# Start-up of the attention stage: first two units' normalisation shared over three engines, with finer-grained waits for the transposed parts and first scores

A Trainium2 kernel in raw Bass, reviewed for correctness before it was run.

## The reference

~~~python
import numpy as np
import jax
import jax.numpy as jnp
def _softmax(x, axis=-1):
    return jax.nn.softmax(x, axis=axis)
def _gelu(x):
    return jax.nn.gelu(x, approximate=True)
def _silu(x):
    return jax.nn.silu(x)
def _sigmoid(x):
    return jax.nn.sigmoid(x)
def _layernorm(x, axis=-1, eps=1e-05):
    m = jnp.mean(x, axis=axis, keepdims=True)
    v = jnp.var(x, axis=axis, keepdims=True)
    return (x - m) / jnp.sqrt(v + eps)
def _scatter_add(tgt, idx, src, axis=0):
    return tgt.at[idx].add(src)
def _segment_sum(src, seg, n):
    return jax.ops.segment_sum(src, seg, n)
kernel_name = 'mk_seq_preln_d1_jaxref_r8_7d34bc'
def setup_inputs(seed: int=0):
    np.random.seed(seed)
    _w = jnp.asarray
    def _L0_attn_setup():
        import jax, jax.numpy as jnp
        import numpy as np
        key = jax.random.key(seed)
        k1, k2, k3 = jax.random.split(key, 3)
        N, S, D = (8, 256, 128)
        x = jax.random.normal(k1, (N, S, D), dtype=jnp.float32)
        std = np.sqrt(2.0 / D).astype(np.float32)
        w_lhs = jax.random.normal(k2, (1, 1, D), dtype=jnp.float32) * std
        w_rhs = jax.random.normal(k3, (1, 1, D), dtype=jnp.float32) * std
        return {'x': x, 'w_lhs': w_lhs, 'w_rhs': w_rhs}
    _L0_attn_in = _L0_attn_setup()
    def _L0_ffn_setup():
        import math
        import jax, jax.numpy as jnp
        import numpy as np
        TOP_K = 2
        _GELU_C = math.sqrt(2.0 / math.pi)
        def gelu_new(x):
            return 0.5 * x * (1.0 + jnp.tanh(_GELU_C * (x + 0.044715 * x * x * x)))
        key = jax.random.key(seed)
        ks = jax.random.split(key, 6)
        B, T, C, E, H = (2, 256, 128, 8, 512)
        s_in = 1.0 / math.sqrt(C)
        s_hid = 1.0 / math.sqrt(H)
        return {'x': jax.random.normal(ks[0], (B, T, C), dtype=jnp.float32), 'router_w': jax.random.normal(ks[1], (E, C), dtype=jnp.float32) * s_in, 'w_fc': jax.random.normal(ks[2], (E, C, H), dtype=jnp.float32) * s_in, 'b_fc': jax.random.normal(ks[3], (E, H), dtype=jnp.float32) * 0.02, 'w_proj': jax.random.normal(ks[4], (E, H, C), dtype=jnp.float32) * s_hid, 'b_proj': jax.random.normal(ks[5], (E, C), dtype=jnp.float32) * 0.02}
    _L0_ffn_in = _L0_ffn_setup()
    _d = {'L0_attn_x': _L0_attn_in['x'], 'L0_attn_w_lhs': _L0_attn_in['w_lhs'], 'L0_attn_w_rhs': _L0_attn_in['w_rhs'], 'L0_ffn_router_w': _L0_ffn_in['router_w'], 'L0_ffn_w_fc': _L0_ffn_in['w_fc'], 'L0_ffn_b_fc': _L0_ffn_in['b_fc'], 'L0_ffn_w_proj': _L0_ffn_in['w_proj'], 'L0_ffn_b_proj': _L0_ffn_in['b_proj']}
    _x0 = _d['L0_attn_x']
    _d['L0_attn_x'] = jax.random.normal(jax.random.fold_in(jax.random.key(seed), 1), (4, 1024, 128), dtype=_x0.dtype)
    del _x0
    return _d
def reference(L0_attn_x, L0_attn_w_lhs, L0_attn_w_rhs, L0_ffn_router_w, L0_ffn_w_fc, L0_ffn_b_fc, L0_ffn_w_proj, L0_ffn_b_proj):
    def _L0_attn_ref(x, w_lhs, w_rhs):
        import jax, jax.numpy as jnp
        import numpy as np
        lhs = x * w_lhs
        rhs = x * w_rhs
        scores = jnp.einsum('nsd,ntd->nst', lhs, rhs)
        attn = jax.nn.softmax(scores, axis=2)
        return jnp.einsum('nst,ntd->nsd', attn, x)
    def _L0_ffn_ref(x, router_w, w_fc, b_fc, w_proj, b_proj):
        import math
        import jax, jax.numpy as jnp
        import numpy as np
        TOP_K = 2
        _GELU_C = math.sqrt(2.0 / math.pi)
        def gelu_new(x):
            return 0.5 * x * (1.0 + jnp.tanh(_GELU_C * (x + 0.044715 * x * x * x)))
        B, T, C = x.shape
        E = router_w.shape[0]
        N = B * T
        xf = x.reshape(N, C)
        logits = xf @ router_w.T
        probs = jax.nn.softmax(logits, axis=-1)
        topk_probs, topk_idx = jax.lax.top_k(probs, TOP_K)
        topk_probs = topk_probs / jnp.sum(topk_probs, axis=-1, keepdims=True)
        combine = jnp.zeros((N, E), dtype=x.dtype).at[jnp.arange(N)[:, None], topk_idx].add(topk_probs)
        h = gelu_new(jnp.einsum('nc,ech->neh', xf, w_fc) + b_fc)
        out = jnp.einsum('neh,ehc->nec', h, w_proj) + b_proj
        y = jnp.einsum('nec,ne->nc', out, combine)
        return y.reshape(B, T, C)
    x = L0_attn_x
    x = x + _L0_attn_ref(_layernorm(x, axis=-1), L0_attn_w_lhs, L0_attn_w_rhs)
    x = x + _L0_ffn_ref(_layernorm(x, axis=-1), L0_ffn_router_w, L0_ffn_w_fc, L0_ffn_b_fc, L0_ffn_w_proj, L0_ffn_b_proj)
    return x
_drawn_inputs = setup_inputs
def setup_inputs(seed=0):
    import zlib
    import numpy as np
    out = dict(_drawn_inputs(seed))
    spreads = {}
    factors = {'L0_ffn_b_fc': 6.116, 'L0_ffn_b_proj': 4.093}
    for name, (base, spread) in spreads.items():
        noise = np.random.default_rng([zlib.crc32(name.encode()), seed]).standard_normal(out[name].shape)
        drawn = base * np.exp(spread * noise) if base else spread * noise
        out[name] = jnp.asarray(drawn.astype(out[name].dtype))
    for name, factor in factors.items():
        out[name] = (out[name] * factor).astype(out[name].dtype)
    return out
~~~

## The kernel before

This version passed the check below.

Parts that the change does not touch are left out, as marked.

~~~python
import math
from contextlib import ExitStack
import concourse.bass as bass
from concourse import mybir
P = 128
F32 = mybir.dt.float32
F32R = mybir.dt.float32r
F16 = mybir.dt.float16
U32 = mybir.dt.uint32
I32 = mybir.dt.int32
ALU = mybir.AluOpType
ACT = mybir.ActivationFunctionType
AX_X = mybir.AxisListType.X
RMAX = bass.bass_isa.ReduceOp.max
EPS = 1e-5
TOP = 2.0 ** 14
TO_WHOLE = 1.5 * 2.0 ** 23
def preln_attention_moe(nc, x, w_lhs, w_rhs, router_wT, w_fc, b_fc, w_proj, b_proj, out):
    NT = x.shape[1]
    D = x.shape[2]
    E = router_wT.shape[1]
    HID = w_fc.shape[2]
    HC = HID // P
    B = 4
    BT = NT // B
    S = BT * P
    N = NT * P
    K = 2
    ROW = D + 4
    NUMBER, FIRST_EXPERT, GATES = D, D + 1, D + 2
    H = 2
    W = H * P
    NB = 8
    FULL = 3 * NB
    NTILES = FULL + (K * N + E * (P - 1)) // P - H * FULL
    TURNS = -(-NTILES // NB)
    NTABLE = TURNS * NB
    for n in (2, 3, 4):
        assert (K * n * S - E * (W - 1)) // W >= (n - 1) * NB
    GROUPS = [slice(0, NB), slice(NB, 2 * NB), slice(2 * NB, FULL), slice(FULL, NTABLE)]
    ORDER = list(range(2 * NB))
# ... lines 42 to 45 left out
    NH = 4
    NR = 2 * NB
    slots = nc.dram_tensor("slots", [E * N, ROW], F32, kind="Internal").ap()
    SPARE = K * N + E * W
    results = nc.dram_tensor("results", [SPARE + NTABLE * W, D], F32, kind="Internal").ap()
    assert D == P and NT % (B * 8) == 0 and E == 8
    with ExitStack() as ctx:
        def sb(name, shape, dt):
            return ctx.enter_context(nc.sbuf_tensor(name, shape, dt))
        def sem(name):
            return ctx.enter_context(nc.semaphore(name))
        TU = BT // 2
        UNITS = 2 * B
        HALF = TU * P
        AUG = D + 1 + E
        RING = 12
        assert HALF == 512 and TU == 4
        ROUNDS = [(b * BT + half * TU, b * BT + half * TU + TU) if b == B - 2 else (b * BT, (b + 1) * BT)
                  for b in range(B) for half in range(2 if b == B - 2 else 1)]
        ROUNDS_BY = [sum(stop <= (b + 1) * BT for _, stop in ROUNDS) for b in range(B)]
# ... lines 66 to 177 left out
        bank = [ctx.enter_context(nc.psum_tensor(f"bank{i}", [P, 512], F32)) for i in range(2)]
        sc_ps = ctx.enter_context(nc.psum_tensor("sc_ps", [P, 4, 512], F32))
        av_ps = ctx.enter_context(nc.psum_tensor("av_ps", [P, 2, 512], F32))
        att = av_ps[:, :, :].rearrange("p a (t c) -> p (a t) c", t=2)
        def halves(r):
            start, stop = ROUNDS[r]
            return slice(start % BT // TU, (start % BT + stop - start) // TU)
        def within(r):
            start, stop = ROUNDS[r]
            return slice(start % BT, start % BT + stop - start)
        def rank_at(r):
            start, stop = ROUNDS[r]
            n = (stop - start) // TU * (TU + 1) * E
            return bank[1][:, 0:n] if r + 1 < len(ROUNDS) else av_ps[:, 1, 256:256 + n]
        x0_in = sem("x0_in")
        x_in = [sem(f"x_in{i}") for i in range(B)]
# ... lines 194 to 198 left out
        piece_peaks = sem("piece_peaks")
        consts = sem("consts")
        busy_made = sem("busy_made")
        stats_made = sem("stats_made")
        moments_made = sem("moments_made")
        var_made = sem("var_made")
        spread_made = sem("spread_made")
        mean_turned = sem("mean_turned")
        rstd_made = sem("rstd_made")
        shift_made = sem("shift_made")
        h_made = sem("h_made")
        second_h_made = sem("second_h_made")
        h_turned = sem("h_turned")
        hThi_made = sem("hThi_made")
        qhi_made = sem("qhi_made")
        hTlo_made = sem("hTlo_made")
        qlo_made = sem("qlo_made")
        w_made = sem("w_made")
        rwhi_made = sem("rwhi_made")
        rwlo_made = sem("rwlo_made")
        hrw_made = sem("hrw_made")
        hrw_kept = sem("hrw_kept")
        xlogits_made = sem("xlogits_made")
        scored = sem("scored")
        max_made = sem("max_made")
# ... lines 224 to 282 left out
        N_CONSTS = 24 + len(GROUPS) + len(ends)
        FIRST = [(r, c) for r in range(TU) for c in range(2)]
        SECOND = [(4, 0), (5, 0), (4, 1), (6, 0), (5, 1), (7, 0), (6, 1), (7, 1)]
        BLOCKS = FIRST + SECOND
        MAXES = len(FIRST) + len(SECOND)
        EXPS = 2 * BT
        def kept(r):
            return sc_ps[:, r % TU, :]
        def block_bank(n):
            r, c = BLOCKS[n]
            if n < len(FIRST):
                return kept(r) if c == 0 else bank[r % 2][:, :]
            return bank[(r + 1) % 2][:, :] if c == 0 else kept(r)
        def exp_source(n):
            if n < BT:
                return bank[(n // 2 + 1) % 2][:, :] if n % 2 else kept(n // 2)
            return kept(n - BT) if n < BT + TU else again[:, n - BT - TU, :]
        def exp_rows(n):
            if n < BT:
                return (n // 2, TU + n // 2)[n % 2]
            return (n - TU, n - BT - TU)[n >= BT + TU]
        SCORED_WITH = {9: 2, 11: 4, 13: 6}
        SCORED = [n for n in range(MAXES) if n not in SCORED_WITH]
        SHIFTS = BT + TU
        GROUP = 4
        def route_bank(b):
            return av_ps[:, 0, :] if b == 0 else bank[1][:, :]
        def normalised(u, t):
            return (second_h_made, t + 1) if u == 1 else (h_made, TU * (u - (u > 1)) + t + 1)
        def scored_at(b, n):
            return len(SCORED) * b + SCORED.index(n) + 1
        def shifted_at(b, n):
            return SHIFTS * b + n + 1
        def attended_at(m):
            return m // GROUP + 1
        def maxed_at(b, n):
            return MAXES * b + n + 1
        def exp_at(b, n):
            return EXPS * b + n + 1
        def token_tile(u, t):
            return u * TU + t
        PIECES = BT
# ... lines 325 to 330 left out
        def make_table(eng, link, settle, group):
# ... lines 332 to 336 left out
            k_, at, e_, row, last = tile_id[:, of], tile_at[:, of], of_expert[:, of], tile_row[:, of], tile_last[:, of]
            last_row, first, end = (per_expert[:, i, :] for i in range(3))
            link(eng.tensor_tensor(count[:, :], next_slot[:, :], region[:, :], ALU.subtract))
            yield
# ... lines 341 to 429 left out
            elif not last_group:
# ... lines 431 to 435 left out
                settle()
            eng.scalar_tensor_tensor(out=tile_start[:, of], in0=e_, scalar=float(N), in1=last, op0=ALU.mult, op1=ALU.add).then_inc(table_made, 1)
        def halves_of(k):
            return H if ORDER[k] < FULL else 1
# ... lines 440 to 453 left out
        DIGIT = E.bit_length() - 1
# ... lines 455 to 482 left out
        LATE = NTILES - 5
# ... lines 484 to 486 left out
        def _(sp):
            sp.dma_start(res[:, 0:TU, :], x[:, 0:TU, :]).then_inc(x0_in, 16)
            sp.dma_start(res[:, TU:BT, :], x[:, TU:BT, :]).then_inc(x_in[0], 16)
            sp.dma_start(w_d[:, 0:1], w_lhs).then_inc(w_in, 16)
            sp.dma_start(w_d[:, 1:2], w_rhs).then_inc(w_in, 16)
            sp.dma_start(rwT[:, :], router_wT).then_inc(rw_in, 16)
            for b in range(1, B):
                sp.dma_start(res[:, b * BT:(b + 1) * BT, :], x[:, b * BT:(b + 1) * BT, :]).then_inc(x_in[b], 16)
            sp.dma_start(bfc[:, :, :], b_fc).then_inc(small_in, 16)
            sp.dma_start(bpr[:, :, :], b_proj.unsqueeze(0).to_broadcast([P, E, D])).then_inc(small_in, 16)
# ... lines 497 to 522 left out
            for u in range(2 * B):
                sp.wait_ge(added, u + 1)
                sp.dma_start(out[:, u * TU:(u + 1) * TU, :], res[:, u * TU:(u + 1) * TU, :]).then_inc(stored, 16)
            sp.wait_ge(stored, 16 * 2 * B)
        @block.gpsimd
        def _(pool):
            for m in (ident, ident16):
                pool.memset(m[:, :], 0.0).then_inc(consts, 1)
            pool.memset(minus_half[:, :], -0.5).then_inc(consts, 1)
            pool.memset(euler[:, :], math.e).then_inc(consts, 1)
            pool.iota(expert_id[:, :, :], pattern=[[0, BT], [1, E]], base=0, channel_multiplier=0,
                      allow_small_or_imprecise_dtypes=True).then_inc(consts, 1)
            pool.iota(region[:, :], pattern=[[N, E]], base=0, channel_multiplier=0,
                      allow_small_or_imprecise_dtypes=True).then_inc(consts, 1)
            pool.iota(next_slot[:, :], pattern=[[N, E]], base=0, channel_multiplier=0,
                      allow_small_or_imprecise_dtypes=True).then_inc(consts, 1)
            pool.iota(row_id[:, :], pattern=[[K, NT]], base=0, channel_multiplier=K * NT,
                      allow_small_or_imprecise_dtypes=True).then_inc(consts, 1)
            for of in GROUPS:
                pool.iota(tile_id[:, of], pattern=[[1, of.stop - of.start]], base=0, channel_multiplier=0,
                          allow_small_or_imprecise_dtypes=True).then_inc(consts, 1)
                pool.iota(tile_at[:, of], pattern=[[P if of.start == FULL else W, of.stop - of.start]], base=0, channel_multiplier=0,
                          allow_small_or_imprecise_dtypes=True).then_inc(consts, 1)
            for zeros in ends:
                pool.memset(zeros[:, 0:E], 0.0).then_inc(consts, 1)
            for a in range(NB):
                ins = pool.memset(digit[:, a:a + 1], float(E ** a))
            ins.then_inc(consts, 1)
            pool.iota(place[:, :], pattern=[[1, H]], base=0, channel_multiplier=H,
                      allow_small_or_imprecise_dtypes=True).then_inc(consts, 1)
            pool.iota(small_place[:, :], pattern=[[0, 1]], base=0, channel_multiplier=1,
                      allow_small_or_imprecise_dtypes=True).then_inc(consts, 1)
            pool.iota(spare[:, :, :], pattern=[[W, NTABLE], [1, H]], base=SPARE, channel_multiplier=H,
                      allow_small_or_imprecise_dtypes=True).then_inc(consts, 1)
            pool.memset(taken[:, :, TU:TU + 1, :], 0.0).then_inc(consts, 1)
            pool.memset(ones16[:, :], 1.0).then_inc(consts, 1)
            pool.memset(ones_r[:, :].bitcast(F32), 1.0).then_inc(consts, 1)
            pool.memset(neg_cols[:, :, :], 0.0).then_inc(consts, 1)
            pool.memset(h_aug[:, :, :, D:D + 1], 1.0).then_inc(consts, 1)
            pool.wait_ge(consts, N_CONSTS - 3)
            pool.affine_select(out=before[:, :], in_=ones16[:, :], compare_op=ALU.is_gt, fill=0.0,
                               base=0, pattern=[[1, P]], channel_multiplier=-1).then_inc(consts, 1)
            for m in (ident, ident16):
                pool.affine_select(out=m[:, :], in_=m[:, :], compare_op=ALU.not_equal, fill=1.0,
                                   base=0, pattern=[[-1, P]], channel_multiplier=1).then_inc(consts, 1)
            def scale(u):
                pool.wait_ge(moments_made, u + 1)
                if u >= 2:
                    pool.wait_ge(shift_made, u - 1)
                pool.tensor_scalar(neg_mean[:, u % 2, :], moments[:, u % 2, :, 0], -1.0, 1.0, ALU.mult, ALU.mult).then_inc(mean_turned, 1)
                pool.wait_ge(var_made, u + 1)
                if u >= 2:
                    pool.wait_ge(*normalised(u - 2, TU - 1))
                    pool.wait_ge(spread_made, u - 1)
                pool.tensor_tensor(rstd[:, u % 2, :], var_eps[:, u % 4, :], minus_half[:, 0:TU], ALU.pow).then_inc(rstd_made, 1)
                pool.wait_ge(rstd_made, u + 1)
                pool.wait_ge(mean_turned, u + 1)
                pool.tensor_tensor(shift[:, u % 2, :], neg_mean[:, u % 2, :], rstd[:, u % 2, :], ALU.mult).then_inc(shift_made, 1)
            def scale_ln2(u):
                mine = rstd2[:, (u // 2) % 2, (u % 2) * TU:(u % 2 + 1) * TU]
                pool.wait_ge(ln2_moments, u + 1)
                pool.tensor_scalar(neg_mean2[:, u % 2, :], moments2[:, u % 2, :, 0], -1.0, 1.0, ALU.mult, ALU.mult).then_inc(ln2_mean, 1)
                pool.wait_ge(ln2_var, u + 1)
                if u >= 2:
                    pool.wait_ge(h2hi_made, u - 1)
# ... lines 588 to 591 left out
                pool.wait_ge(ln2_mean, u + 1)
                pool.tensor_tensor(shift2[:, u % 2, :], neg_mean2[:, u % 2, :], mine, ALU.mult).then_inc(ln2_shift, 1)
            def low_part(i):
                raw, hi, lo = piece(i)
                pool.wait_ge(w_scaled, i + 1)
                pool.tensor_tensor(lo, raw, hi, ALU.subtract).then_inc(w_split, 1)
            def beside_sums(u):
                pool.wait_ge(inv_made, u + 1)
            EMPTY_PIECES = -(-E * H * ROW // HID)
# ... lines 601 to 606 left out
            def store_empty(half):
                pool.wait_ge(empty_made, 2)
                first = slots.rearrange("(e n) r -> e n r", e=E)[:, 0:W, :].rearrange("e (p h) r -> p e (h r)", h=H)
                of = slice(half * E // 2, (half + 1) * E // 2)
                pool.dma_start(first[:, of, :], empty[:, of, :, :].rearrange("p e h r -> p e (h r)")).then_inc(emptied, 16)
            def dispatch(b, i):
                t, k = divmod(i, K)
# ... lines 614 to 626 left out
            PACE_OWN = (11, 12, 13, 14, 15)
            PACE_MAX = (0, 2, 4)
            PACE_NEXT = (0, 1, 2, 3, 4, 5, 6, 7)
            SCATTERS = K * BT
# ... lines 631 to 634 left out
                        continue
                    pool.wait_ge(exp_made, exp_at(b + 1, n))
                    dispatch(b, i)
            def dispatch_max(b):
                for i, n in enumerate(PACE_MAX):
                    pool.wait_ge(max_made, maxed_at(b + 2, n))
                    dispatch(b, len(PACE_OWN) + i)
            def dispatch_next(b, part):
                for i, n in enumerate(PACE_NEXT):
                    if i // 4 == part:
                        pool.wait_ge(exp_made, exp_at(b + 2, n))
                        dispatch(b, len(PACE_OWN) + len(PACE_MAX) + i)
            for u in range(4):
                scale(u)
            for b in range(B):
                if b == 1:
                    low_part(2)
                if b == 2:
                    dispatch_max(b - 2)
                    dispatch_next(b - 2, 0)
                if b == B - 1:
                    dispatch_max(b - 2)
                    gate_powers(ROUNDS_BY[b - 1] - 2)
                    dispatch_next(b - 2, 0)
                if b >= 1:
# ... lines 660 to 702 left out
            LAST_SCATTERS = {6: range(0, 8), 7: range(8, SCATTERS)}
# ... lines 704 to 718 left out
        def _(act):
            def normalise(u, t):
                act.wait_ge(shift_made, u + 1)
                b = u // 2
                if b >= 2:
                    act.wait_ge(av_done, attended_at(EXPS * (b - 1) - 1))
                act.activation(h_aug[:, b % 2, (u % 2) * TU + t, 0:D], res[:, token_tile(u, t), :], ACT.Identity,
                               bias=shift[:, u % 2, t:t + 1], scale=rstd[:, u % 2, t:t + 1]).then_inc(h_made, 1)
            def high_parts(u):
                act.wait_ge(h_turned, u + 1)
                b = u // 2
                cols = slice((u % 2) * HALF, (u % 2 + 1) * HALF)
                src = bank[u % 2 if u < 2 else 0][:, :]
                act.activation(hT_hi[:, b % 2, cols], src, ACT.Copy).then_inc(hThi_made, 1)
                act.activation(q_hi[:, b % 2, cols], src, ACT.Copy, scale=w_d[:, 2:3]).then_inc(qhi_made, 1)
            def keep_rows(u):
                act.wait_ge(neg_turned, u + 1)
                act.activation(neg_rows[:, :], bank[0][:, :], ACT.Copy).then_inc(rows_made, 1)
            def keep_again(b, r):
                act.wait_ge(max_made, maxed_at(b, 2 * r + 1))
# ... lines 739 to 748 left out
            def make_h2(u, t):
                act.wait_ge(ln2_shift, u + 1)
                b = u // 2
                n = token_tile(u, t)
                if u >= 1:
                    act.wait_ge(h2lo_made, u)
                scale = rstd2[:, b % 2, (u % 2) * TU + t:(u % 2) * TU + t + 1]
                bias = shift2[:, u % 2, t:t + 1]
                act.activation(h2[:, t, :], res[:, n, :], ACT.Identity, bias=bias, scale=scale).then_inc(h2_made, 1)
            def high_h2(u):
                act.wait_ge(h2_made, TU * (u + 1))
                b = u // 2
                if b >= 2:
                    act.wait_ge(dispatched[b % 2], 16 * K * BT * (b // 2))
                high = stage[:, b % 2, (u % 2) * TU:(u % 2 + 1) * TU, :].bitcast(F16)[:, :, 0:D]
                act.activation(high, h2[:, :, :], ACT.Copy).then_inc(h2hi_made, 1)
            def split_weights(i):
                raw, hi, lo = piece(i)
                if i == 0:
                    act.wait_ge(scales_made, 1)
                act.activation(hi, raw, ACT.Copy, scale=scale_up[:, 0:1])
                act.activation(raw, raw, ACT.Copy, scale=scale_up[:, 0:1]).then_inc(w_scaled, 1)
            act.wait_ge(rw_in, 16)
            act.activation(rw_hi, rwT[:, :], ACT.Copy).then_inc(rwhi_made, 1)
            for t in range(TU):
                normalise(0, t)
            act.wait_ge(w_made, 1)
            for u in range(2):
                high_parts(u)
            for b in range(B):
                if b == 1:
                    split_weights(0)
                    split_weights(1)
                keep_again(b, 0)
                if b == 1:
                    split_weights(2)
                keep_again(b, 1)
# ... lines 786 to 795 left out
                for n in range(BT):
                    exponent(b, n)
                    if n == 0 and b >= 1:
                        high_h2(2 * b - 2)
                    if n in (1, 2, 3, 4) and b + 1 < B:
                        u, t = divmod(2 * (n - 1), TU)
                        normalise(2 * b + 2 + u, t)
# ... lines 803 to 821 left out
            def copy_xT(k, a):
# ... lines 823 to 826 left out
                n = 2 * halves_of(k) * P
                act.activation(xT[:, a % NH, 0:n], bank[a % 2][:, :].bitcast(F16)[:, 0:n], ACT.Copy).then_inc(xT_made, 1)
            def gelu(k, a):
                e = expert_of(digits, k)
# ... lines 831 to 851 left out
            act.wait_ge(table_made, 1)
            copy_xT(0, 0)
            copy_xT(1, 1)
            for t in range(2):
                make_h2(2 * B - 2, t)
            run_each_tile(expert_loader(act, digits), step, 0, lambda group: act.wait_ge(table_made, group + 1))
        @block.tensor
        def _(pe):
            def stay_busy(n):
                for _ in range(n):
                    pe.matmul(av_ps[:, 1, :], busy[:, 0:P], busy[:, :], start=True, stop=True, skip_group_check=True)
            pe.wait_ge(busy_made, 1)
            stay_busy(20)
            pe.wait_ge(consts, N_CONSTS)
            def turn_h(u):
                b = u // 2
                o = bank[u % 2 if u < 2 else 0]
                for t in range(TU):
                    pe.wait_ge(*normalised(u, t))
                    mm = pe.transpose(o[:, t * P:(t + 1) * P], h_aug[:, b % 2, (u % 2) * TU + t, 0:D], ident[:, :])
                mm.then_inc(h_turned, 1)
            def parts_made(u):
                pe.wait_ge(hThi_made, u + 1)
                pe.wait_ge(qhi_made, u + 1)
                pe.wait_ge(hTlo_made, u + 1)
                pe.wait_ge(qlo_made, u + 1)
            def score(b, n):
                r, c = BLOCKS[n]
                rows = slice(r * P, (r + 1) * P)
                cols = slice(c * HALF, (c + 1) * HALF)
                a = b % 2
                o = block_bank(n)
                pe.matmul(o, q_hi[:, a, rows], hT_hi[:, a, cols], start=True, stop=False, skip_group_check=True)
                pe.matmul(o, q_hi[:, a, rows], hT_lo[:, a, cols], start=False, stop=False, skip_group_check=True)
                mm = pe.matmul(o, q_lo[:, a, rows], hT_hi[:, a, cols], start=False, stop=True, skip_group_check=True)
                if n in SCORED:
                    mm.then_inc(scored, 1)
            def turn_negs(u):
                pe.wait_ge(negs_made, u + 1)
                for t in range(TU):
                    mm = pe.transpose(bank[0][:, t * P:(t + 1) * P], neg_cols[:, t, :], ident[:, :])
                mm.then_inc(neg_turned, 1)
            def shift_scores(n):
                pe.matmul(exp_source(n), ones_r[:, :], neg_rows[:, :], start=False, stop=True, skip_group_check=True).then_inc(shifted, 1)
            def spread_rows():
                pe.matmul(bank[1][:, :], ones_r[:, :], neg_rows[:, :], start=True, stop=True, skip_group_check=True).then_inc(rows_spread, 1)
            def attend(b, n, parts=range(TU)):
                m = EXPS * b + n
                if 0 in parts:
                    pe.wait_ge(exp_made, m + 1)
                for t in parts:
                    mm = pe.matmul(att[:, t, 0:AUG], probT[:, m % RING, t * P:(t + 1) * P], h_aug[:, b % 2, exp_rows(n), :],
                                   start=(n % BT == 0 and t % 2 == 0), stop=(n % BT == BT - 1), skip_group_check=True)
                if m % GROUP == GROUP - 1 and TU - 1 in parts:
                    mm.then_inc(av_done, 1)
            def route(b, tiles=range(BT)):
                if 0 in tiles:
                    pe.wait_ge(rwlo_made, 1)
                for t in tiles:
                    rows = slice(t * P, (t + 1) * P)
                    o = route_bank(b)[:, 2 * t * E:2 * (t + 1) * E]
                    pe.matmul(o, hT_hi[:, b % 2, rows], rw_parts[:, :], start=True, stop=False, skip_group_check=True)
                    mm = pe.matmul(o[:, 0:E], hT_lo[:, b % 2, rows], rw_hi, start=False, stop=True, skip_group_check=True)
                if BT - 1 in tiles:
                    mm.then_inc(hrw_made, 1)
            def rank_round(r):
                rank_ps = rank_at(r)
                mine = taken[:, halves(r), :, :]
                pe.wait_ge(taken_made, r + 1)
                n = rank_ps.shape[1] // E
                mm = pe.matmul(rank_ps, before[:, :], mine.rearrange("p a t e -> p (a t e)"), start=True, stop=False,
                               skip_group_check=True)
                for i in range(n):
                    half, t = divmod(i, TU + 1)
                    if t < TU:
                        later_tiles = rank_ps[:, (i + 1) * E:n * E].rearrange("p (t e) -> p t e", e=E)
                        mm = pe.matmul(later_tiles, ones16[:, :], mine[:, half, t:t + 1, :].to_broadcast([P, n - 1 - i, E]), start=False,
                                       stop=(i == n - 2), skip_group_check=True)
                mm.then_inc(ranked, 1)
            turn_h(0)
            turn_h(1)
            stay_busy(8)
            for b in range(B):
                if b == 0:
                    parts_made(0)
                else:
                    pe.wait_ge(exp_made, exp_at(b - 1, 8))
                score(b, 0)
                if b == 0:
                    parts_made(1)
                else:
                    pe.wait_ge(again_shifted, TU * b)
                    for t in range(TU):
                        attend(b - 1, 12, (t,))
                        route(b, (t,))
                    parts_made(2 * b + 1)
                    for t in range(TU):
                        attend(b - 1, 13, (t,))
                        route(b, (TU + t,))
                score(b, 1)
                if b >= 1:
                    pe.wait_ge(exp_made, exp_at(b - 1, 9))
                score(b, 2)
                if b >= 1:
                    pe.wait_ge(hrw_kept, b + 1)
                score(b, 3)
                if b >= 1:
                    pe.wait_ge(exp_made, exp_at(b - 1, 10))
                score(b, 4)
                if b >= 1:
                    attend(b - 1, 14)
                pe.wait_ge(again_kept, TU * b + 1)
                score(b, 5)
                if b >= 1:
                    pe.wait_ge(exp_made, exp_at(b - 1, 11))
                score(b, 6)
                pe.wait_ge(again_kept, TU * b + 2)
                score(b, 7)
# ... lines 970 to 1115 left out
        def _(dve):
            def take_stats(u):
# ... lines 1118 to 1121 left out
                for t in range(TU):
                    ins = dve.bn_stats(stats[:, u % 2, t, :], res[:, token_tile(u, t), :])
                ins.then_inc(stats_made, 1)
                dve.wait_ge(stats_made, u + 1)
                if u >= 2:
                    dve.wait_ge(mean_turned, u - 1)
                for t in range(TU):
                    ins = dve.bn_aggr(moments[:, u % 2, t, :], stats[:, u % 2, t, :])
                ins.then_inc(moments_made, 1)
                dve.wait_ge(moments_made, u + 1)
                if u >= 4:
                    dve.wait_ge(rstd_made, u - 3)
                dve.tensor_scalar(var_eps[:, u % 4, :], moments[:, u % 2, :, 1], EPS, None, ALU.add).then_inc(var_made, 1)
            def take_spread(u):
                dve.wait_ge(var_made, u + 1)
                dve.wait_ge(rstd_made, u + 1)
                at = slice((u % 2) * TU, (u % 2 + 1) * TU)
                dve.tensor_tensor(spread[:, (u // 2) % 2, at], var_eps[:, u % 4, :], rstd[:, u % 2, :], ALU.mult).then_inc(spread_made, 1)
            def low_parts(u):
                dve.wait_ge(hThi_made, u + 1)
                dve.wait_ge(qhi_made, u + 1)
                b = u // 2
                cols = slice((u % 2) * HALF, (u % 2 + 1) * HALF)
                src = bank[u % 2 if u < 2 else 0][:, :]
                dve.tensor_tensor(hT_lo[:, b % 2, cols], src, hT_hi[:, b % 2, cols].bitcast(F32), ALU.subtract).then_inc(hTlo_made, 1)
                dve.scalar_tensor_tensor(out=q_lo[:, b % 2, cols], in0=src, scalar=w_d[:, 2:3], in1=q_hi[:, b % 2, cols].bitcast(F32),
                                         op0=ALU.mult, op1=ALU.subtract).then_inc(qlo_made, 1)
            def keep_hrw(b):
                dve.wait_ge(hrw_made, b + 1)
                o = route_bank(b)[:, 0:2 * BT * E].rearrange("p (t j e) -> p t e j", j=2, e=E)
                dve.tensor_reduce(h_aug[:, b % 2, :, D + 1:AUG], o, AX_X, ALU.add).then_inc(hrw_kept, 1)
                dve.wait_ge(hrw_kept, b + 1)
                dve.wait_ge(spread_made, 2 * b + 2)
                if b >= 2:
                    dve.wait_ge(lg_made, 2 * b - 2)
                dve.tensor_tensor(x_logits[:, b % 2, :, :], h_aug[:, b % 2, :, D + 1:AUG], bc(spread[:, b % 2, :], BT), ALU.mult).then_inc(xlogits_made, 1)
            chain = [0]
            def link(ins):
                chain[0] += 1
                ins.then_inc(dve_chain, 1)
# ... lines 1162 to 1170 left out
            def find_scales():
# ... lines 1172 to 1174 left out
                link(dve.reciprocal(scale_up[:, :], pow2[:, :]))
                link(dve.tensor_scalar(scale_up[:, :], scale_up[:, :], TOP, None, ALU.mult))
                dve.sem_inc(scales_made, 1)
                link(dve.tensor_scalar(scale_down[:, :], pow2[:, :], 1.0 / TOP, None, ALU.mult))
# ... lines 1179 to 1185 left out
            def shift_again(b, r):
                dve.wait_ge(rows_spread, b + 1)
                dve.wait_ge(again_kept, TU * b + r + 1)
                dve.tensor_tensor(again[:, r, :], again[:, r, :], bank[1][:, :], ALU.add).then_inc(again_shifted, 1)
            def join_max(u):
                b, half = divmod(u, 2)
# ... lines 1192 to 1197 left out
                dve.wait_ge(neg_chain, 2 * u + 2)
                dve.tensor_tensor(neg_cols[:, :, 1], neg_max[:, half, :], neg_cols[:, :, 0], ALU.subtract).then_inc(negs_made, 1)
            def bc(ap, n=BT):
                return ap.unsqueeze(2).to_broadcast([P, n, E])
            def add_attention(u):
# ... lines 1203 to 1210 left out
                ins.then_inc(res_made, 1)
                dve.tensor_tensor(lg_part[:, :, :], att[:, :, D + 1:AUG], bc(inv_sum[:, half, :], TU), ALU.mult).then_inc(lgpart_made, 1)
            def add_logits(u):
                b, half = divmod(u, 2)
# ... lines 1215 to 1234 left out
            def split_h2(u):
                b = u // 2
                dve.wait_ge(h2hi_made, u + 1)
                part = stage[:, b % 2, (u % 2) * TU:(u % 2 + 1) * TU, :].bitcast(F16)
                dve.tensor_tensor(part[:, :, D:2 * D], h2[:, :, :], part[:, :, 0:D], ALU.subtract).then_inc(h2lo_made, 1)
            done = [0]
            def route_link(ins):
# ... lines 1242 to 1250 left out
            def picks(r):
# ... lines 1252 to 1280 left out
                first, second = (pick[k][:, mine, :].rearrange("p (a t) e -> p a t e", t=TU) for k in range(K))
                dve.tensor_tensor(taken[:, halves(r), 0:TU, :], first, second, ALU.add).then_inc(taken_made, 1)
            def find_gap(r):
                mine = within(r)
# ... lines 1285 to 1288 left out
                if r >= 1:
                    dve.wait_ge(gate_exp, r)
                dve.tensor_tensor(gap[:, mine], step_down[:, mine], rstd2[:, b % 2, mine], ALU.mult).then_inc(gap_made, 1)
            def keep_ranks(r):
                rank_ps = rank_at(r)
# ... lines 1294 to 1301 left out
            def find_slots(r):
# ... lines 1303 to 1305 left out
                for k in range(K):
                    route_link(dve.tensor_tensor(pick[k][:, mine, :], pick[k][:, mine, :], rank[:, mine, :], ALU.mult))
                route_settle()
                for k in range(K):
# ... lines 1310 to 1319 left out
                dve.wait_ge(slots_made, 4 * r + 3)
                dve.tensor_tensor(rows[:, :, GATES + 1], rows[:, :, GATES], gate2[:, mine], ALU.mult).then_inc(slots_made, 1)
                dve.wait_ge(slots_made, 4 * r + 4)
                dve.tensor_scalar(rows[:, :, FIRST_EXPERT], first_id[0][:, mine], 2.0 * E, None, ALU.add)
                dve.tensor_copy(rows[:, :, NUMBER], row_id[:, at]).then_inc(meta_made, 1)
            first_table = make_table(dve, note, settle, 0)
            dve.memset(busy[:, :], 1.0).then_inc(busy_made, 1)
            for u in range(2):
                take_stats(u)
            dve.wait_ge(w_in, 32)
            dve.tensor_tensor(w_d[:, 2:3], w_d[:, 0:1], w_d[:, 1:2], ALU.mult).then_inc(w_made, 1)
            dve.wait_ge(rwhi_made, 1)
            dve.tensor_tensor(rw_lo, rwT[:, :], rw_hi.bitcast(F32), ALU.subtract).then_inc(rwlo_made, 1)
            dve.wait_ge(consts, N_CONSTS)
            take_spread(0)
            dve.wait_ge(shift_made, 2)
            for t in range(TU):
                dve.tensor_scalar(h_aug[:, 0, TU + t, 0:D], res[:, token_tile(1, t), :], rstd[:, 1, t:t + 1], shift[:, 1, t:t + 1],
                                  ALU.mult, ALU.add).then_inc(second_h_made, 1)
            take_spread(1)
            low_parts(0)
            low_parts(1)
            def steps(of, n):
                for _ in range(n):
                    next(of, None)
            for b in range(B):
                for n in range(8):
                    if b == 0 or n >= 1:
                        row_max(b, n)
                    if b >= 1 and n == 1:
                        take_moments2(2 * b - 2)
                    if b == B - 1 and 1 <= n < 5:
                        steps(early, (1, 2, 2, 2)[n - 1])
                    if b == B - 1 and n == 5:
                        find_gap(ROUNDS_BY[b - 1] - 2)
                join_max(2 * b)
                if b < 2:
                    take_stats((2, 6)[b])
                if b == B - 1:
                    steps(first_table, 7)
                row_max(b, 8)
                if b == 0:
# ... lines 1362 to 1464 left out
            def keep_rows(k, a):
# ... lines 1466 to 1477 left out
                dve.scalar_tensor_tensor(out=chosen_row[:, a, 0:n], in0=first_expert, scalar=e, in1=slot_rows[:, :, NUMBER],
                                         op0=ALU.not_equal, op1=ALU.add).then_inc(row_parts, 1)
                dve.wait_ge(row_parts, k + 1)
                dve.tensor_tensor(row_gate[:, a, 0:n], gate_parts[:, a, 0, 0:n], gate_parts[:, a, 1, 0:n], ALU.add)
# ... lines 1482 to 1529 left out
_INS = ['L0_attn_x', 'L0_attn_w_lhs', 'L0_attn_w_rhs', 'L0_ffn_router_w', 'L0_ffn_w_fc', 'L0_ffn_b_fc',
        'L0_ffn_w_proj', 'L0_ffn_b_proj']
def kernel(**inputs):
# ... lines 1533 to 1551 left out
    for name, a in laid.items():
        a = _np.ascontiguousarray(a)
        arrays[f"in_{name}_dram"] = a
        args.append(nc.dram_tensor(f"in_{name}_dram", a.shape, _mybir.dt.from_np(a.dtype), kind="ExternalInput").ap())
    out = nc.dram_tensor("out_0_dram", laid["x"].shape, _mybir.dt.float32, kind="ExternalOutput").ap()
# ... lines 1557 to 1561 left out
~~~

## The change

The change shortens the time before the first score matmuls. Normalisation of units 0 and 1 is split between ScalarE, VectorE and GpSimd, GpSimd runs `scale(0)` before its last constant masks, and fewer busy matmuls are issued. `low_parts` is divided into `low_hT` and `low_q`, so the low half of hT can start as soon as its high half exists. The first two scores wait for each operand where they use it, and the second unit's `low_q` moves behind the first row maximum.

~~~diff
--- before.py
+++ after.py
@@ -207,8 +207,9 @@
         rstd_made = sem("rstd_made")
         shift_made = sem("shift_made")
         h_made = sem("h_made")
         second_h_made = sem("second_h_made")
+        third_h_made = sem("third_h_made")
         h_turned = sem("h_turned")
         hThi_made = sem("hThi_made")
         qhi_made = sem("qhi_made")
         hTlo_made = sem("hTlo_made")
@@ -307,9 +308,13 @@
         GROUP = 4
         def route_bank(b):
             return av_ps[:, 0, :] if b == 0 else bank[1][:, :]
         def normalised(u, t):
-            return (second_h_made, t + 1) if u == 1 else (h_made, TU * (u - (u > 1)) + t + 1)
+            if u >= 2:
+                return h_made, 2 + TU * (u - 2) + t + 1
+            if t >= 2:
+                return second_h_made, 2 * u + t - 1
+            return (h_made, third_h_made)[u], t + 1
         def scored_at(b, n):
             return len(SCORED) * b + SCORED.index(n) + 1
         def shifted_at(b, n):
             return SHIFTS * b + n + 1
@@ -558,21 +563,17 @@
             pool.memset(ones16[:, :], 1.0).then_inc(consts, 1)
             pool.memset(ones_r[:, :].bitcast(F32), 1.0).then_inc(consts, 1)
             pool.memset(neg_cols[:, :, :], 0.0).then_inc(consts, 1)
             pool.memset(h_aug[:, :, :, D:D + 1], 1.0).then_inc(consts, 1)
-            pool.wait_ge(consts, N_CONSTS - 3)
-            pool.affine_select(out=before[:, :], in_=ones16[:, :], compare_op=ALU.is_gt, fill=0.0,
-                               base=0, pattern=[[1, P]], channel_multiplier=-1).then_inc(consts, 1)
-            for m in (ident, ident16):
-                pool.affine_select(out=m[:, :], in_=m[:, :], compare_op=ALU.not_equal, fill=1.0,
-                                   base=0, pattern=[[-1, P]], channel_multiplier=1).then_inc(consts, 1)
             def scale(u):
                 pool.wait_ge(moments_made, u + 1)
                 if u >= 2:
                     pool.wait_ge(shift_made, u - 1)
                 pool.tensor_scalar(neg_mean[:, u % 2, :], moments[:, u % 2, :, 0], -1.0, 1.0, ALU.mult, ALU.mult).then_inc(mean_turned, 1)
                 pool.wait_ge(var_made, u + 1)
                 if u >= 2:
+                    if u < 4:
+                        pool.wait_ge(*normalised(u - 2, 1))
                     pool.wait_ge(*normalised(u - 2, TU - 1))
                     pool.wait_ge(spread_made, u - 1)
                 pool.tensor_tensor(rstd[:, u % 2, :], var_eps[:, u % 4, :], minus_half[:, 0:TU], ALU.pow).then_inc(rstd_made, 1)
                 pool.wait_ge(rstd_made, u + 1)
@@ -643,9 +644,21 @@
                 for i, n in enumerate(PACE_NEXT):
                     if i // 4 == part:
                         pool.wait_ge(exp_made, exp_at(b + 2, n))
                         dispatch(b, len(PACE_OWN) + len(PACE_MAX) + i)
-            for u in range(4):
+            pool.wait_ge(consts, N_CONSTS - 3)
+            scale(0)
+            pool.affine_select(out=before[:, :], in_=ones16[:, :], compare_op=ALU.is_gt, fill=0.0,
+                               base=0, pattern=[[1, P]], channel_multiplier=-1).then_inc(consts, 1)
+            for m in (ident, ident16):
+                pool.affine_select(out=m[:, :], in_=m[:, :], compare_op=ALU.not_equal, fill=1.0,
+                                   base=0, pattern=[[-1, P]], channel_multiplier=1).then_inc(consts, 1)
+            scale(1)
+            pool.wait_ge(shift_made, 2)
+            for t in range(2):
+                pool.tensor_scalar(h_aug[:, 0, TU + t, 0:D], res[:, token_tile(1, t), :], rstd[:, 1, t:t + 1], shift[:, 1, t:t + 1],
+                                   ALU.mult, ALU.add).then_inc(third_h_made, 1)
+            for u in range(2, 4):
                 scale(u)
             for b in range(B):
                 if b == 1:
                     low_part(2)
@@ -769,9 +782,9 @@
                 act.activation(hi, raw, ACT.Copy, scale=scale_up[:, 0:1])
                 act.activation(raw, raw, ACT.Copy, scale=scale_up[:, 0:1]).then_inc(w_scaled, 1)
             act.wait_ge(rw_in, 16)
             act.activation(rw_hi, rwT[:, :], ACT.Copy).then_inc(rwhi_made, 1)
-            for t in range(TU):
+            for t in range(2):
                 normalise(0, t)
             act.wait_ge(w_made, 1)
             for u in range(2):
                 high_parts(u)
@@ -860,9 +873,9 @@
             def stay_busy(n):
                 for _ in range(n):
                     pe.matmul(av_ps[:, 1, :], busy[:, 0:P], busy[:, :], start=True, stop=True, skip_group_check=True)
             pe.wait_ge(busy_made, 1)
-            stay_busy(20)
+            stay_busy(16)
             pe.wait_ge(consts, N_CONSTS)
             def turn_h(u):
                 b = u // 2
                 o = bank[u % 2 if u < 2 else 0]
@@ -880,10 +893,20 @@
                 rows = slice(r * P, (r + 1) * P)
                 cols = slice(c * HALF, (c + 1) * HALF)
                 a = b % 2
                 o = block_bank(n)
+                first = b == 0 and n < 2
+                if first:
+                    pe.wait_ge(hThi_made, c + 1)
+                    pe.wait_ge(qhi_made, 1)
+                if first and n == 1:
+                    pe.wait_ge(qlo_made, 1)
                 pe.matmul(o, q_hi[:, a, rows], hT_hi[:, a, cols], start=True, stop=False, skip_group_check=True)
+                if first:
+                    pe.wait_ge(hTlo_made, c + 1)
                 pe.matmul(o, q_hi[:, a, rows], hT_lo[:, a, cols], start=False, stop=False, skip_group_check=True)
+                if first:
+                    pe.wait_ge(qlo_made, 1)
                 mm = pe.matmul(o, q_lo[:, a, rows], hT_hi[:, a, cols], start=False, stop=True, skip_group_check=True)
                 if n in SCORED:
                     mm.then_inc(scored, 1)
             def turn_negs(u):
@@ -928,19 +951,15 @@
                         mm = pe.matmul(later_tiles, ones16[:, :], mine[:, half, t:t + 1, :].to_broadcast([P, n - 1 - i, E]), start=False,
                                        stop=(i == n - 2), skip_group_check=True)
                 mm.then_inc(ranked, 1)
             turn_h(0)
+            stay_busy(3)
             turn_h(1)
-            stay_busy(8)
             for b in range(B):
-                if b == 0:
-                    parts_made(0)
-                else:
+                if b >= 1:
                     pe.wait_ge(exp_made, exp_at(b - 1, 8))
                 score(b, 0)
-                if b == 0:
-                    parts_made(1)
-                else:
+                if b >= 1:
                     pe.wait_ge(again_shifted, TU * b)
                     for t in range(TU):
                         attend(b - 1, 12, (t,))
                         route(b, (t,))
@@ -953,8 +972,10 @@
                     pe.wait_ge(exp_made, exp_at(b - 1, 9))
                 score(b, 2)
                 if b >= 1:
                     pe.wait_ge(hrw_kept, b + 1)
+                else:
+                    parts_made(1)
                 score(b, 3)
                 if b >= 1:
                     pe.wait_ge(exp_made, exp_at(b - 1, 10))
                 score(b, 4)
@@ -1136,17 +1157,24 @@
                 dve.wait_ge(var_made, u + 1)
                 dve.wait_ge(rstd_made, u + 1)
                 at = slice((u % 2) * TU, (u % 2 + 1) * TU)
                 dve.tensor_tensor(spread[:, (u // 2) % 2, at], var_eps[:, u % 4, :], rstd[:, u % 2, :], ALU.mult).then_inc(spread_made, 1)
-            def low_parts(u):
+            def low_hT(u):
                 dve.wait_ge(hThi_made, u + 1)
+                b = u // 2
+                cols = slice((u % 2) * HALF, (u % 2 + 1) * HALF)
+                src = bank[u % 2 if u < 2 else 0][:, :]
+                dve.tensor_tensor(hT_lo[:, b % 2, cols], src, hT_hi[:, b % 2, cols].bitcast(F32), ALU.subtract).then_inc(hTlo_made, 1)
+            def low_q(u):
                 dve.wait_ge(qhi_made, u + 1)
                 b = u // 2
                 cols = slice((u % 2) * HALF, (u % 2 + 1) * HALF)
                 src = bank[u % 2 if u < 2 else 0][:, :]
-                dve.tensor_tensor(hT_lo[:, b % 2, cols], src, hT_hi[:, b % 2, cols].bitcast(F32), ALU.subtract).then_inc(hTlo_made, 1)
                 dve.scalar_tensor_tensor(out=q_lo[:, b % 2, cols], in0=src, scalar=w_d[:, 2:3], in1=q_hi[:, b % 2, cols].bitcast(F32),
                                          op0=ALU.mult, op1=ALU.subtract).then_inc(qlo_made, 1)
+            def low_parts(u):
+                low_hT(u)
+                low_q(u)
             def keep_hrw(b):
                 dve.wait_ge(hrw_made, b + 1)
                 o = route_bank(b)[:, 0:2 * BT * E].rearrange("p (t j e) -> p t e j", j=2, e=E)
                 dve.tensor_reduce(h_aug[:, b % 2, :, D + 1:AUG], o, AX_X, ALU.add).then_inc(hrw_kept, 1)
@@ -1330,23 +1358,27 @@
             dve.tensor_tensor(w_d[:, 2:3], w_d[:, 0:1], w_d[:, 1:2], ALU.mult).then_inc(w_made, 1)
             dve.wait_ge(rwhi_made, 1)
             dve.tensor_tensor(rw_lo, rwT[:, :], rw_hi.bitcast(F32), ALU.subtract).then_inc(rwlo_made, 1)
             dve.wait_ge(consts, N_CONSTS)
-            take_spread(0)
-            dve.wait_ge(shift_made, 2)
-            for t in range(TU):
-                dve.tensor_scalar(h_aug[:, 0, TU + t, 0:D], res[:, token_tile(1, t), :], rstd[:, 1, t:t + 1], shift[:, 1, t:t + 1],
-                                  ALU.mult, ALU.add).then_inc(second_h_made, 1)
+            for u in range(2):
+                dve.wait_ge(shift_made, u + 1)
+                for t in range(2, TU):
+                    dve.tensor_scalar(h_aug[:, 0, u * TU + t, 0:D], res[:, token_tile(u, t), :], rstd[:, u, t:t + 1], shift[:, u, t:t + 1],
+                                      ALU.mult, ALU.add).then_inc(second_h_made, 1)
+                if u == 0:
+                    take_spread(u)
+            low_parts(0)
+            low_hT(1)
             take_spread(1)
-            low_parts(0)
-            low_parts(1)
             def steps(of, n):
                 for _ in range(n):
                     next(of, None)
             for b in range(B):
                 for n in range(8):
                     if b == 0 or n >= 1:
                         row_max(b, n)
+                    if b == 0 and n == 0:
+                        low_q(1)
                     if b >= 1 and n == 1:
                         take_moments2(2 * b - 2)
                     if b == B - 1 and 1 <= n < 5:
                         steps(early, (1, 2, 2, 2)[n - 1])
~~~

## The check

The check is the build for the chip, then a run in the instruction-level simulator with its race detector on. The run must end, and the outputs must be finite and agree with the reference within bounds. The ways it can end:

A. it passes
B. a data race: two accesses to the same memory (SBUF, PSUM or DRAM) that nothing orders, a PSUM bank conflict among them
C. a semaphore race: a wait that different increments can meet, or an increment or clear that is not ordered with a wait and can change what the wait sees
D. deadlock or hang: instructions wait on each other for ever, whether the build finds the cycle, the simulator stops, or the run times out
E. NaN or inf turns up in an output or on the way
F. wrong values: finite, but they differ from the reference by more than the check allows
G. a read of memory that was never written or still holds another tile's data, or an access out of bounds
H. the build refuses the kernel: no space, an operand or instruction that the hardware rules do not allow, or a check of the builder such as low-precision accumulation
I. the chip stops the program with an error

## The review, before the run

**Normalisation counts.** ScalarE now increments `h_made` twice for unit 0 and four times per unit from unit 2 on. `2 + TU * (u - 2) + t + 1` gives 3..6 for u=2, which matches. VectorE produces `second_h_made` 1, 2 (unit 0) and 3, 4 (unit 1), and `2 * u + t - 1` gives the same values. GpSimd produces `third_h_made` 1, 2. Each semaphore has one incrementing engine. Safe.

**`rstd` and `shift` reuse.**
- `scale(2)` waits `h_made` 2, `second_h_made` 2 and `spread_made` 1.
- `scale(3)` waits `third_h_made` 2, `second_h_made` 4 and `spread_made` 2.
- These cover all the new readers. GpSimd waits `shift_made` 2 before reading its own results.

**`h_aug` and `res`.** The GpSimd writes cover columns 0:D, apart from the memset column D. PE waits `third_h_made` in `turn_h(1)`. Later overwrites of `res` and `h_aug` come behind `av_done`, so they are ordered through PE.

**Constants.** `scale(0)` comes after `wait_ge(consts, N_CONSTS - 3)`, so `minus_half` is written. VectorE finishes both `take_stats` calls before it waits for `N_CONSTS`, so moving the masks behind `scale(0)` makes no cycle.

**Deadlock.** VectorE issues `second_h_made` 4 before `low_parts(0)`, so `turn_h(1)` can finish. `low_hT(1)` precedes `row_max(0, 0)`, and score 0 needs only unit 0. `low_q(1)` follows that maximum, and `parts_made(1)` is not waited for until score 3. No cycle.

**PE writes to the banks.** Score 1 goes to `bank[0]`, which holds unit 0's transpose. Before it, PE has waited `hThi_made`, `qhi_made`, `hTlo_made` and `qlo_made` for unit 0. Score 2 goes to `sc_ps`. Score 3 goes to `bank[1]` after `parts_made(1)`. The PE side is ordered.

**Reads of the transposed bank: least trusted.** `high_parts(u)` makes two ScalarE reads of one bank:
- `hT_hi`, which increments `hThi_made`;
- `q_hi`, which increments `qhi_made`.

The old `low_parts` waited for both before VectorE touched that bank. The new `low_hT(u)` has only `dve.wait_ge(hThi_made, u + 1)` and then reads the same `src`. The wait on `qhi_made` now comes in `low_q`, after that read. Nothing orders ScalarE's `q_hi` read against VectorE's `hT_lo` read of the same bank and partitions.

For u=1 the overlap is likely in time as well as in theory. VectorE has finished `low_parts(0)` or is about to, while ScalarE waits for `h_turned` 2. Once `hThi_made` reaches 2, ScalarE starts a 512-column read of `bank[1]` for `q_hi`. VectorE starts a 512-column read of the same bank for `hT_lo`. At 1.2 and 0.96 GHz each streams for about half a microsecond. Later units lose the same ordering on `bank[0]`, because `low_parts` now calls `low_hT`.

There is no ordinary read/write hazard here. The PSUM page of the Trainium skill, however, counts ScalarE-read against VectorE-read on one bank and quadrant as a collision, with an error and wrong read data. The rest of the kernel respects this: `keep_again` waits for `max_made` before ScalarE copies a block that VectorE has reduced. The open question is whether the detector counts two reads as a bank conflict.

**Numerics and operands.** The GpSimd `tensor_scalar` does the same fp32 multiply-add on SBUF operands as VectorE did. One more semaphore should fit. The split of the scores does not change the order of accumulation.

Chances: A 33%, B 57%, C 2%, D 2%, E 1%, F 2%, G 1%, H 1%, I 1%.

Forecast: B.

## The result

The version failed with a data race.

~~~text
PsumBankConflict: PSUM bank conflict (core 0): DVE READ(bank0) and the earlier Activation READ(bank0) both use PSUM bank 0, partitions 0-31, and nothing orders them: the earlier instruction is Activation instruction #5 and engine DVE is only synchronized with Activation instructions through #4. Two engines may not access one 2048-byte PSUM bank within the same 32-partition quadrant at the same time, reads included and whether or not their bytes overlap (here partitions 0-127 on Activation and 0-127 on DVE): the bank is one single-ported RAM per partition and the hardware does not arbitrate. On trn2 the NEFF runs to completion and NRT reports TRAINIUM_NC_ERROR_TYPE_PSUM_COLLISION (NRT_EXEC_COMPLETED_WITH_ERR, code 1004), a colliding read can return corrupted data and a colliding Activation or DVE write is mostly dropped; measured for every pairing of a PE write, an Activation read or write and a DVE read or write in one block, clean across quadrants and across banks. Order the two with a semaphore wait, or put them on different banks. (neuron-cc's scheduler fences such pairs, in a pass concourse does not run; Tile serializes the accesses to each PSUM bank.)
Prior Instruction I-1755 : ACT Activation out=[dt.float32r@q_hi_set:[[2048, 128], [1, 512]]] in=[dt.float32@bank0_set:[[512, 128], [1, 512]], 0, dt.float32@w_d_set+2:[[3, 128], [1, 1]], 0] func=ActivationFunctionType.Copy  update:S[qhi_made]++1
Current Instruction I-8687 : DVE TensorTensor wait:S[hThi_made]>=1 out=[dt.float32r@hT_lo_set:[[2048, 128], [1, 512]]] in=[dt.float32@bank0_set:[[512, 128], [1, 512]], dt.float32@hT_hi_set:[[2048, 128], [1, 512]]] op=AluOpType.subtract  update:S[hTlo_made]++1
~~~

## The repair

A later version passed the same check. Against the failing version:

~~~diff
--- before.py
+++ after.py
@@ -204,18 +204,19 @@
         var_made = sem("var_made")
         spread_made = sem("spread_made")
         mean_turned = sem("mean_turned")
         rstd_made = sem("rstd_made")
         shift_made = sem("shift_made")
         h_made = sem("h_made")
         second_h_made = sem("second_h_made")
         third_h_made = sem("third_h_made")
         h_turned = sem("h_turned")
+        h_turned_again = sem("h_turned_again")
         hThi_made = sem("hThi_made")
         qhi_made = sem("qhi_made")
         hTlo_made = sem("hTlo_made")
         qlo_made = sem("qlo_made")
         w_made = sem("w_made")
         rwhi_made = sem("rwhi_made")
         rwlo_made = sem("rwlo_made")
         hrw_made = sem("hrw_made")
         hrw_kept = sem("hrw_kept")
@@ -318,18 +319,20 @@
             return len(SCORED) * b + SCORED.index(n) + 1
         def shifted_at(b, n):
             return SHIFTS * b + n + 1
         def attended_at(m):
             return m // GROUP + 1
         def maxed_at(b, n):
             return MAXES * b + n + 1
         def exp_at(b, n):
             return EXPS * b + n + 1
+        def second_turn(u):
+            return sc_ps[:, TU - 1 - u, :]
         def token_tile(u, t):
             return u * TU + t
         PIECES = BT
         def piece(i):
             return raw_fc[:, i * HID:(i + 1) * HID], wfc_hi[:, i, :], wfc_lo[:, i, :]
         def over(ap, n):
             return ap.unsqueeze(1).to_broadcast([P, n, E])
         def per(ap, n):
             return ap.unsqueeze(2).to_broadcast([P, n, E])
@@ -877,18 +880,22 @@
             stay_busy(16)
             pe.wait_ge(consts, N_CONSTS)
             def turn_h(u):
                 b = u // 2
                 o = bank[u % 2 if u < 2 else 0]
                 for t in range(TU):
                     pe.wait_ge(*normalised(u, t))
                     mm = pe.transpose(o[:, t * P:(t + 1) * P], h_aug[:, b % 2, (u % 2) * TU + t, 0:D], ident[:, :])
                 mm.then_inc(h_turned, 1)
+                if u < 2:
+                    for t in range(TU):
+                        mm = pe.transpose(second_turn(u)[:, t * P:(t + 1) * P], h_aug[:, 0, u * TU + t, 0:D], ident[:, :])
+                    mm.then_inc(h_turned_again, 1)
             def parts_made(u):
                 pe.wait_ge(hThi_made, u + 1)
                 pe.wait_ge(qhi_made, u + 1)
                 pe.wait_ge(hTlo_made, u + 1)
                 pe.wait_ge(qlo_made, u + 1)
             def score(b, n):
                 r, c = BLOCKS[n]
                 rows = slice(r * P, (r + 1) * P)
                 cols = slice(c * HALF, (c + 1) * HALF)
@@ -946,19 +953,19 @@
                                skip_group_check=True)
                 for i in range(n):
                     half, t = divmod(i, TU + 1)
                     if t < TU:
                         later_tiles = rank_ps[:, (i + 1) * E:n * E].rearrange("p (t e) -> p t e", e=E)
                         mm = pe.matmul(later_tiles, ones16[:, :], mine[:, half, t:t + 1, :].to_broadcast([P, n - 1 - i, E]), start=False,
                                        stop=(i == n - 2), skip_group_check=True)
                 mm.then_inc(ranked, 1)
             turn_h(0)
-            stay_busy(3)
+            stay_busy(2)
             turn_h(1)
             for b in range(B):
                 if b >= 1:
                     pe.wait_ge(exp_made, exp_at(b - 1, 8))
                 score(b, 0)
                 if b >= 1:
                     pe.wait_ge(again_shifted, TU * b)
                     for t in range(TU):
                         attend(b - 1, 12, (t,))
@@ -1156,25 +1163,29 @@
             def take_spread(u):
                 dve.wait_ge(var_made, u + 1)
                 dve.wait_ge(rstd_made, u + 1)
                 at = slice((u % 2) * TU, (u % 2 + 1) * TU)
                 dve.tensor_tensor(spread[:, (u // 2) % 2, at], var_eps[:, u % 4, :], rstd[:, u % 2, :], ALU.mult).then_inc(spread_made, 1)
             def low_hT(u):
                 dve.wait_ge(hThi_made, u + 1)
                 b = u // 2
                 cols = slice((u % 2) * HALF, (u % 2 + 1) * HALF)
-                src = bank[u % 2 if u < 2 else 0][:, :]
+                src = second_turn(u) if u < 2 else bank[0][:, :]
+                if u < 2:
+                    dve.wait_ge(h_turned_again, u + 1)
+                else:
+                    dve.wait_ge(qhi_made, u + 1)
                 dve.tensor_tensor(hT_lo[:, b % 2, cols], src, hT_hi[:, b % 2, cols].bitcast(F32), ALU.subtract).then_inc(hTlo_made, 1)
             def low_q(u):
                 dve.wait_ge(qhi_made, u + 1)
                 b = u // 2
                 cols = slice((u % 2) * HALF, (u % 2 + 1) * HALF)
-                src = bank[u % 2 if u < 2 else 0][:, :]
+                src = second_turn(u) if u < 2 else bank[0][:, :]
                 dve.scalar_tensor_tensor(out=q_lo[:, b % 2, cols], in0=src, scalar=w_d[:, 2:3], in1=q_hi[:, b % 2, cols].bitcast(F32),
                                          op0=ALU.mult, op1=ALU.subtract).then_inc(qlo_made, 1)
             def low_parts(u):
                 low_hT(u)
                 low_q(u)
             def keep_hrw(b):
                 dve.wait_ge(hrw_made, b + 1)
                 o = route_bank(b)[:, 0:2 * BT * E].rearrange("p (t j e) -> p t e j", j=2, e=E)
                 dve.tensor_reduce(h_aug[:, b % 2, :, D + 1:AUG], o, AX_X, ALU.add).then_inc(hrw_kept, 1)
~~~

## Which parts matter

Each of these was run through the same check:

- the repair without its part at lines 955 to 955 (from `stay_busy(3)`) of the failing version: passed the check
- the repair without its part at lines 1171 to 1171 (from `src = bank[u % 2 if u < 2 else 0][:, :]`) of the failing version: passed the check
- the repair without its part at lines 886 to 886 (from `def parts_made(u):`) of the failing version: deadlocked ("DeadlockException: Deadlock detected! / simulate(): machine quiescent with 23 timeline(s) still parked — deadlock: /   core 0 I-1760: parked on SemWait { wait: SyncWait { sync_type: semaphore, id: 136, ant_name: Some("max_made"), wait_mode: sem_ge_imm, wait_value: Some(2), wait_reg: None }, receive_overhead_ns: 8 }")
- only the part of the repair at lines 213 to 213 (from `hThi_made = sem("hThi_made")`) of the failing version: failed with a data race, as before
- only the part of the repair at lines 327 to 327 (from `def token_tile(u, t):`) of the failing version: failed with a data race, as before
- only the part of the repair at lines 955 to 955 (from `stay_busy(3)`) of the failing version: failed with a data race, as before

## Why

The change split `low_parts` into `low_hT` and `low_q`. The old function waited for `hThi_made` and `qhi_made` before VectorE touched the transposed bank. The new `low_hT` keeps only `dve.wait_ge(hThi_made, u + 1)` and then reads `src = bank[u % 2 if u < 2 else 0][:, :]`. The `qhi_made` wait now sits in `low_q`, behind that read.

ScalarE's `high_parts(u)` reads the same `src` twice. The first read makes `hT_hi` and increments `hThi_made`. The second makes `q_hi` and increments `qhi_made`. VectorE's `hT_lo` read is therefore ordered after the first read only.

The message can be counted out from the code as printed. ScalarE's activations in order are `rw_hi` (1), `normalise(0, 0)` (2), `normalise(0, 1)` (3), `hT_hi` for u=0 (4) and `q_hi` for u=0 (5). The VectorE instruction carries `wait:S[hThi_made]>=1`, which number 4 meets, so VectorE is "only synchronized with Activation instructions through #4". Number 5 writes `q_hi_set` from `bank0_set`, and VectorE reads `bank0_set` over the same 128 partitions. The reported pair is thus u=0. By the same lines u=1 has the fault on `bank[1]`. Any later call through `low_parts` loses the same wait on `bank[0]`; those calls lie in lines left out, so whether something else orders them there cannot be seen. The tool reported one pair only.

The repair keeps the early start by giving VectorE its own copy.
- `turn_h` transposes units 0 and 1 a second time into `second_turn(u)`, which is `sc_ps` slot 3 or 2, and increments `h_turned_again`.
- `low_hT` reads that copy for `u < 2`, after `dve.wait_ge(h_turned_again, u + 1)`.
- For later units `low_hT` waits for `qhi_made` again, which is the old order.

This is a cure and does not merely silence the check: the two engines either read different banks or are ordered by a semaphore. The borrowed slots are safe. `score(0, 4)` is the first score to write slot 2 and `score(0, 6)` the first to write slot 3, and both come after `parts_made(1)` in PE order. That call waits for `hTlo_made` 2 and `qlo_made` 2.

The runs of parts narrow it further.
- Line 1171 is the `src` line of `low_q`. Without its change the check passes, because `low_q` already waits for `qhi_made` before reading the original bank. It is not needed.
- The `stay_busy` change is not needed either, and alone it leaves the race.
- The new semaphore alone and the new helper alone only add names, and the race stays.
- Without the second transposes the kernel deadlocks. `h_turned_again` is then never incremented, so VectorE stops in `low_hT(0)`, before `row_max(0, 0)` in its code. PE stops in `score(0, 0)` at its wait for `hTlo_made`. In ScalarE's code `keep_again(0, 0)` follows `high_parts(1)` and waits for `maxed_at(0, 1)`, which is 2; the printed parked wait on `max_made` fits this.

The `low_hT` part was neither left out nor run alone. A smaller repair would put `dve.wait_ge(qhi_made, u + 1)` into `low_hT` for every u, restoring the old order at the cost of the overlap. That is not run.

## On a chip

It can do harm on a chip: the PSUM page of the Trainium skill reports that overlapping ScalarE and VectorE reads of one bank and quadrant raise a collision error (status 1004) and mostly return wrong data. That needs the two reads to overlap in time, which no run above shows for this kernel.

## The review in hindsight

The review named the cause and chose the right letter. The deciding step was to list both ScalarE reads in `high_parts`, each with its own semaphore, and to ask which of the two `low_hT` still waits for: "Nothing orders ScalarE's `q_hi` read against VectorE's `hT_lo` read of the same bank and partitions." It also saw that later units lose the same order, which the repair's `else` branch restores.

One step was not needed for the letter. It argued from timing and put the weight on u=1, "likely in time as well as in theory". The tool reported u=0, where the same wait is missing. The check works from ordering, so the first trip was enough and no estimate of overlap was needed.

The 33% left on a pass rested on "The open question is whether the detector counts two reads as a bank conflict". The skill page the review cites counts reads against reads, and `keep_again`'s wait, which it also cited, showed the kernel already ordering such pairs.

## What to carry to other kernels

When a wait on several semaphores is split so that work can start earlier, list for each moved wait every access it used to order, not only the operand it is named after. In PSUM this includes reads against reads: two engines reading one bank in the same quadrant must be ordered or use different banks. If one engine fills two outputs from one bank, the semaphore of the first output does not free the bank for another engine.
